# A change to a kernel

A Trainium2 kernel in raw Bass. Each change is traced through the code before it is run; then its result is given, and at the end why.

## The inputs

The reference program's inputs, by name, type and shape:

~~~text
x: float32 [64, 64, 256]
ctx_2048: float32 [64, 64, 256]
mask_BxS2_ff1: float32 [64, 64]
g_xattn: float32 [2]
g_ffn: float32 [2]
L0_xattn_Wq: float32 [64, 64]
L0_xattn_bq: float32 [64]
L0_xattn_Wk: float32 [64, 64]
L0_xattn_bk: float32 [64]
L0_xattn_Wv: float32 [64, 64]
L0_xattn_bv: float32 [64]
L0_xattn_Wo: float32 [64, 64]
L0_xattn_bo: float32 [64]
L0_ffn_router_w: float32 [256, 8]
L0_ffn_gate_proj: float32 [8, 256, 128]
L0_ffn_up_proj: float32 [8, 256, 128]
L0_ffn_down_proj: float32 [8, 128, 256]
L1_xattn_Wq: float32 [256, 256]
L1_xattn_bq: float32 [256]
L1_xattn_Wk: float32 [256, 256]
L1_xattn_bk: float32 [256]
L1_xattn_Wv: float32 [256, 256]
L1_xattn_bv: float32 [256]
L1_xattn_Wqf: float32 [64, 16]
L1_xattn_Wkf: float32 [64, 16]
L1_xattn_Wo: float32 [256, 256]
L1_xattn_bo: float32 [256]
L1_ffn_ln_w: float32 [256]
L1_ffn_ff_ln_w: float32 [256]
L1_ffn_wq: float32 [256, 2048]
L1_ffn_wk: float32 [256, 512]
L1_ffn_wv: float32 [256, 512]
L1_ffn_wo: float32 [2048, 256]
L1_ffn_wg: float32 [256, 16]
L1_ffn_w1: float32 [16, 256, 256]
L1_ffn_w3: float32 [16, 256, 256]
L1_ffn_w2: float32 [16, 256, 256]
~~~

## The kernel

This version passes the check below. Parts that the changes do not touch are left out, as marked.

~~~python
from contextlib import ExitStack
import numpy as np
import concourse.bass as bass
from concourse import mybir
fp32 = mybir.dt.float32
fp32r = mybir.dt.float32r
ALU = mybir.AluOpType
ACT = mybir.ActivationFunctionType
AX = mybir.AxisListType.X
BATCH, SEQ, DIM = 64, 64, 256
ROWS = BATCH * SEQ
PART = 128
TILES = ROWS // PART
# ... lines 14 to 33 left out
MOE_TILES = {"moe0": (16, 16), "moe1": (20, 12)}
def moe_blocks(tiles, experts, top):
    return (tiles * PART * top - experts) // PART + experts
class Ticks:
    def __init__(self):
        self.n = 0
    def one(self):
        self.n += 1
        return 1
class Router:
    def __init__(self, nc, st, name, stage, h, c, EXPERTS, TOP, norm, GRP, slot=None, wk=None, expert=None, rows=None):
        sb = lambda n, s, d=fp32: st.enter_context(nc.sbuf_tensor(f"{name}_r_{n}", s, d))
        sem = lambda n: nc.alloc_semaphore(f"{name}_r_{n}")
        n = MOE_TILES[stage][h]
        self.n, self.h, self.c, self.stage, self.EXPERTS, self.TOP, self.norm, self.GRP = n, h, c, stage, EXPERTS, TOP, norm, GRP
# ... lines 49 to 69 left out
        self.wk = sb("wk", [PART, n, TOP])[:] if wk is None else wk
# ... lines 71 to 79 left out
        self.idx_ready, self.wk_ready, self.expert_ready = sem("idx"), sem("wk"), sem("expert")
# ... lines 81 to 100 left out
    def spread(self, dve, g, row):
        stats, mv, var = self.stats, self.mv, self.var
        for t in range(self.GRP):
            dve.bn_stats(stats[:, t, :], row(self.GRP * g + t)).then_inc(self.stat, self.stat_ticks.one())
        dve.wait_ge(self.stat, self.stat_ticks.n)
        for t in range(self.GRP):
            dve.bn_aggr(mv[:, t, :], stats[:, t, :]).then_inc(self.stat, self.stat_ticks.one())
# ... lines 108 to 111 left out
        else:
            dve.tensor_tensor(var[:], mv[:, :, 0], mv[:, :, 0], ALU.mult).then_inc(self.stat, self.stat_ticks.one())
            dve.wait_ge(self.stat, self.stat_ticks.n)
            dve.tensor_tensor(var[:], var[:], mv[:, :, 1], ALU.add).then_inc(self.stat, self.stat_ticks.one())
# ... lines 116 to 121 left out
    def centre(self, dve, g):
        dve.wait_ge(self.rstd_ready, g + 1)
        past(dve, self.row_ready, self.GRP * g)
        dve.scalar_tensor_tensor(out=self.shift[:], in0=self.mv[:, :, 0], scalar=-1.0, in1=self.rstd[:],
                                 op0=ALU.mult, op1=ALU.mult).then_inc(self.shift_ready, 1)
# ... lines 127 to 165 left out
    def choose(self, dve, first, tiles, graded):
        s = slice(first, first + tiles)
        E, route, ticks, top8, TOP = self.EXPERTS, self.route, self.ticks, self.top8, self.TOP
        dve.wait_ge(self.score_out, graded)
        for t in range(first, first + tiles):
            dve.max(top8[:, t, :], self.score[:, t, 0:E]).then_inc(route, ticks.one())
        dve.wait_ge(route, ticks.n)
        dve.memset(top8[:, s, TOP:8], LOWEST).then_inc(route, ticks.one())
# ... lines 174 to 176 left out
        for t in range(first, first + tiles):
            dve.match_replace(self.left[:, t, :], top8[:, t, :], self.score[:, t, :], MARK).then_inc(route, ticks.one())
        dve.wait_ge(route, ticks.n)
        dve.tensor_tensor(self.picked[:, s, :], self.left[:, s, 0:E], self.score[:, s, 0:E], ALU.not_equal
                          ).then_inc(route, ticks.one())
    def tally(self, dve):
        dve.wait_ge(self.route, self.ticks.n)
        dve.tensor_reduce(self.count[:], self.picked[:].rearrange("p t e -> p e t"), AX, ALU.add).then_inc(self.count_ready, 1)
# ... lines 185 to 197 left out
    def place(self, dve):
# ... lines 199 to 201 left out
        dve.tensor_tensor(above, self.kept[:, 0:E].unsqueeze(2).to_broadcast([PART, E, n]),
                          self.thr[:, 0:n].unsqueeze(1).to_broadcast([PART, E, n]), ALU.is_gt).then_inc(route, ticks.one())
        dve.wait_ge(route, ticks.n)
        dve.tensor_reduce(self.blocks_of[:], above, AX, ALU.add).then_inc(route, ticks.one())
        dve.wait_ge(route, ticks.n)
        dve.tensor_copy(run[0][:, pad:], self.blocks_of[:]).then_inc(route, ticks.one())
        now, d = 0, 1
        while d < E:
            dve.wait_ge(route, ticks.n)
            dve.tensor_tensor(run[1 - now][:, pad:], run[now][:, pad:], run[now][:, pad - d:pad + E - d], ALU.add
                              ).then_inc(route, ticks.one())
            now, d = 1 - now, 2 * d
        self.sums = run[now]
        dve.wait_ge(route, ticks.n)
        dve.tensor_tensor(self.base[:], run[now][:, pad:], self.blocks_of[:], ALU.subtract).then_inc(route, ticks.one())
        dve.tensor_scalar(self.ended[:], run[now][:, pad:], self.order[:], None, ALU.is_le).then_inc(route, ticks.one())
        dve.wait_ge(route, ticks.n)
        dve.tensor_scalar(self.base[:], self.base[:], float(PART), 1.0, ALU.mult, ALU.add).then_inc(route, ticks.one())
        dve.tensor_reduce(self.passed[:], self.ended[:], AX, ALU.add).then_inc(self.passed_ready, 1)
        dve.wait_ge(route, ticks.n)
        dve.tensor_tensor(self.key[:], self.kept[:, E:].rearrange("p (t e) -> p t e", e=E),
                          self.base[:].unsqueeze(1).to_broadcast([PART, n, E]), ALU.add).then_inc(route, ticks.one())
        dve.wait_ge(route, ticks.n)
        dve.tensor_tensor(self.key[:], self.key[:], self.picked[:], ALU.mult).then_inc(route, ticks.one())
        dve.wait_ge(route, ticks.n)
        for t in range(n):
            dve.max(self.top8[:, t, :], self.key[:, t, :]).then_inc(route, ticks.one())
        dve.wait_ge(route, ticks.n)
        dve.tensor_scalar_add(self.slot, self.top8[:, :, 0:self.TOP], -1.0).then_inc(self.idx_ready, 1)
    def limits(self, dve, out, more, done):
        E = self.EXPERTS
        dve.wait_ge(self.route, self.ticks.n)
        dve.tensor_scalar_add(out, self.sums[0:1, self.pad + E - self.TOP:self.pad + E], float(more)).then_inc(done, 1)
# ... lines 235 to 243 left out
    def weigh(self, dve):
        E, n, route, ticks, weight, wsum = self.EXPERTS, self.n, self.route, self.ticks, self.weight, self.wsum
        dve.wait_ge(self.exp_ready, 1)
        dve.tensor_tensor(weight[:], weight[:], self.picked[:], ALU.mult).then_inc(route, ticks.one())
        dve.wait_ge(route, ticks.n)
        dve.tensor_reduce(wsum[:], weight[:], AX, ALU.add).then_inc(route, ticks.one())
        dve.wait_ge(route, ticks.n)
        dve.reciprocal(wsum[:], wsum[:]).then_inc(route, ticks.one())
        dve.wait_ge(route, ticks.n)
        dve.tensor_tensor(weight[:], weight[:], wsum[:].unsqueeze(2).to_broadcast([PART, n, E]), ALU.mult
                          ).then_inc(route, ticks.one())
        dve.wait_ge(route, ticks.n)
        same = self.left[:, :, 0:E]
        for k in range(self.TOP):
            dve.tensor_tensor(same, self.key[:], self.top8[:, :, k:k + 1].to_broadcast([PART, n, E]), ALU.is_equal
                              ).then_inc(route, ticks.one())
            dve.wait_ge(route, ticks.n)
            dve.tensor_tensor(same, same, weight[:], ALU.mult).then_inc(route, ticks.one())
            dve.wait_ge(route, ticks.n)
            dve.tensor_reduce(self.wk[:, :, k], same, AX, ALU.add).then_inc(self.wk_ready, 1)
# ... lines 264 to 267 left out
        to = self.c["moe_rows"][self.h]
# ... lines 269 to 284 left out
    def leave(self, sp):
# ... lines 286 to 288 left out
        sp.dma_start(self.out[1], self.wk).then_inc(self.saved, 16)
# ... lines 290 to 296 left out
def stage_softmax_attention(nc, x_in, x_out, ctx, c):
    HEADS, GROUPS, KC, T, HALF, PAIRS = 16, 4, 8, 256, 2, 8
    SPLIT = 3 * KC
    LOAD, RING, KEEP = 4, 16, 4
# ... lines 301 to 303 left out
    sem = lambda n: nc.alloc_semaphore("soft_" + n)
    with st:
# ... lines 306 to 310 left out
        gate, shift = sb("gate", [PART, 1]), sb("shift", [PART, 1])
# ... lines 312 to 326 left out
        packed, sums = sb("packed", [PART, 2, T]), sb("sums", [PART, 2, T])
        rsum, on = sb("rsum", [PART, T]), sb("on", [PART, 2, T])
# ... lines 329 to 340 left out
        const_in, zeroed, gate_ready, shift_ready = sem("const_in"), sem("zeroed"), sem("gate"), sem("shift")
        ident_ready, rep_init, bias_mm = sem("ident"), sem("rep_init"), sem("bias_mm")
        x_in_s, c_in_s = ([sem(f"{n}{i}") for i in range(RING // LOAD)] for n in ("x", "c"))
# ... lines 344 to 354 left out
        stored = [sem(f"stored{i}") for i in range(KEEP)]
# ... lines 356 to 365 left out
        with nc.Block() as block:
            @block.sync
            def _(sp):
# ... lines 369 to 382 left out
                for i in every:
# ... lines 384 to 396 left out
                    if live(i - 3):
                        sp.wait_ge(xo_ready, i - 2)
                        sp.dma_start(x_out[i - 3], xo[:, (i - 3) % KEEP, :]).then_inc(stored[(i - 3) % KEEP], 16)
# ... lines 400 to 409 left out
                for s in range(KEEP):
                    sp.wait_ge(stored[s], 16 * TILES // KEEP)
# ... lines 412 to 415 left out
            def _(pool):
# ... lines 417 to 426 left out
                for i in every:
# ... lines 428 to 451 left out
                    if live(n):
# ... lines 453 to 456 left out
                        pool.tensor_tensor(roped[:], by_cos[:], by_sin[:], ALU.add).then_inc(roped_ready, 1)
# ... lines 458 to 460 left out
                    if live(t):
                        pool.wait_ge(rsum_ready, t + 1)
                        past(pool, wo_ready, t - 1)
                        pool.tensor_tensor(on[:, t % 2, :], packed[:, t % 2, :], rsum[:], ALU.mult).then_inc(on_ready, 1)
# ... lines 465 to 470 left out
            def _(act):
                act.wait_ge(const_in, 16 * NCONST)
                act.wait_ge(zeroed, 6)
                act.activation(gate[:], cols[:, 6:7], ACT.Tanh).then_inc(gate_ready, 1)
# ... lines 475 to 488 left out
                for i in every:
# ... lines 490 to 501 left out
                    if live(n):
                        act.wait_ge(low_ready, n + 1)
                        past(act, qkrot_ready, n - 1)
                        act.activation(xn[:, n % 2, :], xt[:, n % RING, :], ACT.Identity, bias=low[:], scale=rstd[:]
# ... lines 506 to 536 left out
                    if live(t):
# ... lines 538 to 541 left out
                        act.activation(y[:, t % 2, :], p_x[1][:, 0:T], ACT.Identity, bias=shift[:], scale=gate[:]
                                       ).then_inc(y_ready, 1)
            @block.vector
            def _(dve):
# ... lines 546 to 551 left out
                dve.tensor_scalar(shift[:], p_x[0][:, 7:8], cols[:, 4:5], gate[:], ALU.add, ALU.mult
                                  ).then_inc(shift_ready, 1)
                def rope(n, rotated):
# ... lines 555 to 559 left out
                    for s in range(2):
                        b = 2 * s + int(rotated)
                        dve.scalar_tensor_tensor(out=out[:, s * T:(s + 1) * T], in0=p_x[1][:, s * T:(s + 1) * T],
                                                 scalar=cols[:, b:b + 1], in1=table[:, s * T:(s + 1) * T],
                                                 op0=ALU.add, op1=ALU.mult).then_inc(done, 1)
# ... lines 565 to 576 left out
                for i in every:
                    new = i + 5
                    maxima(i, 0)
                    if live(new):
                        dve.wait_ge(x_in_s[new // LOAD % 4], 16 * (new // RING + 1))
                        dve.bn_stats(stats[:], xt[:, new % RING, :]).then_inc(stats_ready, 1)
# ... lines 583 to 596 left out
                    if live(new):
                        dve.wait_ge(rstd_ready, new + 1)
                        dve.scalar_tensor_tensor(out=low[:], in0=mv[:, 0:1], scalar=-1.0, in1=rstd[:],
                                                 op0=ALU.mult, op1=ALU.mult).then_inc(low_ready, 1)
# ... lines 601 to 614 left out
                    if live(t):
                        dve.wait_ge(pack_in[t % 2], PACK * (t // 2 + 1))
                        past(dve, on_ready, t)
                        dve.reciprocal(rsum[:], sums[:, t % 2, :]).then_inc(rsum_ready, 1)
            @block.tensor
            def _(pe):
# ... lines 621 to 663 left out
                def project(n, rotated):
# ... lines 665 to 669 left out
                    else:
                        pe.wait_ge(xn_ready, n + 1)
                        pe.wait_ge(c_in_s[n // LOAD % 4], 16 * (n // RING + 1))
# ... lines 673 to 675 left out
                    pe.matmul(p_x[1][:, T:2 * T], w_in[:, 2 + r, :], ct[:, n % RING, :], start=True, stop=True
                              ).then_inc(qkrot_ready if rotated else qk_ready, 1)
                for i in every:
# ... lines 679 to 690 left out
                    past(pe, vaug_ready, min(v, TILES))
                    past(pe, peak_ready, min(n, TILES))
# ... lines 693 to 704 left out
                    if live(v):
                        for sc in range(HALF):
                            mm = pe.matmul(p_x[0][:, sc * PART:(sc + 1) * PART],
                                           ct[:, v % RING, sc * PART:(sc + 1) * PART], w_in[:, 4, :], start=True, stop=True)
# ... lines 709 to 714 left out
                    if live(t):
                        pe.wait_ge(on_ready, t + 1)
                        past(pe, sin_done, 2 * min(i + 5, TILES))
# ... lines 718 to 720 left out
                    if routed(i - 5) or i in (RANK, RANK + 1):
                        past(pe, vaug_ready, min(i + 4, TILES))
                        past(pe, peak_ready, min(i + 2, TILES))
# ... lines 724 to 767 left out
def experts(nc, name, x_in, x_out, w_gate, w_up, w_down, c, EXPERTS, HIDDEN, TOP, norm, skip=None, then=None):
    KC = DIM // PART
    MC = HIDDEN // PART
    COUNT = MOE_TILES[name]
    EVERY = 2
    SUMS = 3 * KC // MC
    STORE_LAG, LOAD_LAG = 4, 5
    PARTS = len(COUNT)
    FIRST = [sum(COUNT[:h]) for h in range(PARTS)]
    tiles_of = lambda h: range(FIRST[h], FIRST[h] + COUNT[h])
    NEW = COUNT[1]
    GRP = 4
    GROUPS = NEW // GRP
    BLOCKS = [moe_blocks(n, EXPERTS, TOP) for n in COUNT]
    START = [sum(BLOCKS[:h]) for h in range(PARTS)]
    ALL = sum(BLOCKS)
# ... lines 784 to 787 left out
    HELD = 3 if then is None else 12
    AHEAD = MC == 1
    st = ExitStack()
    sem = lambda n: nc.alloc_semaphore(f"{name}_{n}")
    xs_rows = c["moe_rows"]
    ys_rows = [nc.dram_tensor(f"{name}_ys_rows", (SLOTS[0], DIM), fp32, kind="Internal").ap(), c["moe_ys"][0:SLOTS[1], :]]
    with st:
        def sb(n, s, d=fp32, of=st):
            return of.enter_context(nc.sbuf_tensor(f"{name}_{n}", s, d))
        own = st
        if then is not None:
            own = ExitStack()
            with ExitStack() as early:
                sb("first", [PART, LinearEarly.WEND], of=early)
                yg, xd = sb("yg", [PART, HELD, TOP, DIM], of=early), sb("xd", [PART, SUMS, DIM], of=early)
            ahead = then(nc, st)
        wk, slot_id = sb("wk", [PART, TILES, TOP]), sb("slot_id", [PART, TILES, TOP], U32)
        w_hi, w_lo = (sb(n, [PART, EXPERTS, KC, W2], fp32r, own) for n in ("w_hi", "w_lo"))
        if then is None:
# ... lines 807 to 810 left out
            yg, xd = sb("yg", [PART, HELD, TOP, DIM]), sb("xd", [PART, SUMS, DIM])
            filled = max(RAWS * KC * W2, (NEW + GRP) * DIM) - (HELD * TOP + SUMS) * DIM
# ... lines 813 to 817 left out
        if then is not None:
# ... lines 819 to 823 left out
        sk = sb("sk", [PART, SUMS, DIM]) if norm == "rms" else None
        ident = sb("ident", [PART, PART], of=own)
        g_col, gate = sb("g_col", [PART, 1], of=own), sb("gate", [PART, 1], of=own)
        expert_of, until = sb("expert_of", [1, ALL], U32, own), sb("until", [1, TOP], U32, own)
        spare = sb("spare", [1, 4], of=own)
        new = slice(FIRST[1], TILES)
        route = Router(nc, own, name, name, 1, c, EXPERTS, TOP, norm, GRP, slot_id[:, new, :], wk[:, new, :], expert_of[:, START[1]:], x_new)
        bank = lambda n: own.enter_context(nc.psum_tensor(f"{name}_{n}", [PART, CHUNK], fp32))
        p_t, p_gu, p_at, p_y = ([bank(f"{n}{i}") for i in range(2)] for n in ("pt", "pgu", "pat", "py"))
        const_in, gate_ready, table_in = sem("const_in"), sem("gate"), sem("table")
        x_in_s = [sem(f"x{g}") for g in range(GROUPS)]
        raw_in = [sem(f"raw{i}") for i in range(RAWS)]
        whi_ready, wlo_ready, gated, until_ready = sem("whi"), sem("wlo"), sem("gated"), sem("until")
        down_in = [sem(f"down{e}") for e in range(EXPERTS)]
        xs_in = [sem(f"xs{i}") for i in range(3)]
        xt_mm, xhi_ready, xlo_ready = sem("xt_mm"), sem("xhi"), sem("xlo")
        gu_mm, silu_ready, act_ready = sem("gu_mm"), sem("silu"), sem("act")
# ... lines 841 to 852 stand in the diff
        RANK = CHOOSE + 3 * GROUPS
        PLACE, MAP, WEIGH = RANK + 1, RANK + 3, RANK + 5
        if then is not None:
            own.close()
            linear = LinearAttention(ahead, st)
        LATE = FIRST[1]
        def written(eng, blocks):
            for i in range(3):
                eng.wait_ge(ys_out[i], 16 * ((blocks - i + 2) // 3))
        def combined_behind(b):
            t, rest = divmod(b - START[1] - 6, EVERY)
            return t if rest == 0 and 0 <= t < COUNT[0] and b < ALL else None
        with nc.Block() as block:
            @block.sync
            def _(sp):
# ... lines 868 to 877 left out
                    if b == START[1]:
                        sp.wait_ge(route.sent, 16 * NEW * TOP)
                    past(sp, xt_mm, b - 2)
                    sp.dma_start(xs[:, b % 3, :], xs_rows[h][n * PART:(n + 1) * PART]).then_inc(xs_in[b % 3], 16)
                def load_sum(t):
                    past(sp, stored[t % SUMS], 16 * (t // SUMS))
                    sp.dma_start(xd[:, t % SUMS, :], x_in[t]).then_inc(xd_in[t % SUMS], 16)
                    if norm == "rms":
# ... lines 886 to 892 stand in the diff
                            sp.wait_ge(stored[i], 16 * ((t - i) // SUMS + 1))
                def prepare(b):
                    if b in range(2, 2 + 2 * ahead.PIECES, 2):
                        ahead.load_weights(sp, b // 2 - 1)
                    if b == 12:
                        ahead.load_consts(sp)
                    for n in range(2):
                        if b == 13 + 2 * n:
# ... lines 901 to 904 left out
                def load_new(g):
                    at_ = FIRST[1] + GRP * g
                    sp.dma_start(x_new[:, GRP * g:GRP * (g + 1), :], x_in[at_:at_ + GRP].rearrange("t p d -> p t d")
                                 ).then_inc(x_in_s[g], 16)
                for b in range(-3, ALL):
                    if b + 3 < EXPERTS:
                        load_w(b + 3)
                    if b + 3 < ALL:
                        load_rows(b + 3)
                    if b + 3 < EXPERTS:
                        load_down(b + 3)
                    if AHEAD and b + 3 < GROUPS:
                        load_new(b + 3)
                    if not AHEAD and b + 3 == EXPERTS:
                        sp.wait_ge(wlo_ready, EXPERTS)
                        for g in range(GROUPS):
                            load_new(g)
                    if b == START[1]:
# ... lines 923 to 929 stand in the diff
                        store_sum(t)
                    if then is not None:
                        prepare(b - START[1])
                behind = [t for t in (combined_behind(b) for b in range(ALL)) if t is not None]
# ... lines 934 to 950 stand in the diff
            @block.gpsimd
            def _(pool):
                route.clear(pool)
                for g in range(GROUPS):
                    route.root(pool, g)
                if then is not None:
                    ahead.clear(pool)
                def gather(t, k):
                    apart = then is None and t >= FIRST[1]
                    if not apart:
                        past(pool, final, t - HELD + 1)
                    h = int(t >= FIRST[1])
                    pool.indirect_dma_start(
# ... lines 964 to 970 stand in the diff
                written(pool, START[1])
                for t in tiles_of(0):
                    for k in range(TOP):
                        if AHEAD:
                            pool.wait_ge(y_ready, START[1] + TOP * t + k)
                        gather(t, k)
                if then is not None:
                    ahead.root(pool, 0)
                    written(pool, ALL)
                    for t in tiles_of(1):
# ... lines 981 to 988 left out
                for k in reversed(range(TOP)):
                    stored_to = pool.value_load(until[0:1, TOP - 1 - k:TOP - k], min_val=START[1] + 4, max_val=ALL + 3)
                    pool.wait_ge(y_ready, stored_to)
                    pool.tensor_tensor(spare[0:1, 0:1], route.half_neg[0:1, 0:1], route.half_neg[0:1, 0:1], ALU.add).then_inc(reached, 1)
                    pool.wait_ge(reached, TOP - k)
                    for t in tiles_of(1):
                        gather(t, k)
            @block.scalar
            def _(act):
# ... lines 998 to 1000 left out
                for dst, src in zip((slot_id[:, 0:COUNT[0], :], wk[:, 0:COUNT[0], :], expert_of[:, 0:BLOCKS[0]]), c[name + "_tables"]):
# ... lines 1002 to 1004 left out
                act.activation(gate[:], g_col[:], ACT.Tanh).then_inc(gate_ready, 1)
# ... lines 1006 to 1029 left out
                for b in range(-2, ALL + 2):
                    if b + 2 < EXPERTS:
                        high(b + 2)
                    if b + 2 < ALL:
# ... lines 1034 to 1037 left out
                    if 0 <= b + 1 < ALL:
# ... lines 1039 to 1042 left out
                    if 0 <= b < ALL:
# ... lines 1044 to 1054 left out
                    if then is not None and b - START[1] in range(16, 16 + 2 * ahead.PIECES, 2):
                        ahead.high(act, (b - START[1] - 16) // 2)
                if then is not None:
                    linear.scalar(act, lambda: written(act, ALL))
            @block.vector
            def _(dve):
                sums = Ticks()
                def low(e):
                    for k in range(KC):
                        dve.wait_ge(whi_ready, KC * e + k + 1)
                        if norm == "layer":
                            op = dve.tensor_tensor(w_lo[:, e, k, :], raw[:, e % RAWS, k, :], w_hi[:, e, k, :].bitcast(fp32), ALU.subtract)
                        else:
                            op = dve.scalar_tensor_tensor(out=w_lo[:, e, k, :], in0=raw[:, e % RAWS, k, :], scalar=route.norm_w[:, k:k + 1],
                                                          in1=w_hi[:, e, k, :].bitcast(fp32), op0=ALU.mult, op1=ALU.subtract)
                    op.then_inc(wlo_ready, 1)
                route.prepare(dve)
                def routing(b):
# ... lines 1073 to 1084 left out
                        route.place(dve)
                        route.limits(dve, until[:], START[1] + 3, until_ready)
                    if b == WEIGH:
                        route.weigh(dve)
                        if norm == "layer":
                            dve.wait_ge(route.wk_ready, TOP)
                            dve.tensor_scalar(wk[:], wk[:], gate[:], None, ALU.mult).then_inc(gated, 1)
                            dve.wait_ge(gated, 1)
# ... lines 1093 to 1099 stand in the diff
                    for k in range(TOP):
                        past(dve, added, sums.n if k else 0)
                        op = dve.scalar_tensor_tensor(out=row, in0=taken(t, k), scalar=wk[:, t, k:k + 1], in1=row,
                                                      op0=ALU.mult, op1=ALU.add)
                        if norm == "layer" and k == TOP - 1:
                            op.then_inc(final, 1)
                        else:
                            op.then_inc(added, sums.one())
                    if norm == "rms":
                        dve.wait_ge(added, sums.n)
                        dve.scalar_tensor_tensor(out=row, in0=row, scalar=gate[:], in1=sk[:, t % SUMS, :],
                                                 op0=ALU.mult, op1=ALU.add).then_inc(final, 1)
                dve.wait_ge(table_in, 48)
                dve.wait_ge(gate_ready, 1)
                for b in range(-2, ALL + 1):
                    if b + 2 < EXPERTS:
                        low(b + 2)
                    if b + 2 < ALL:
# ... lines 1118 to 1121 left out
                    if 0 <= b + 1 < ALL:
                        dve.wait_ge(silu_ready, b + 2)
                        past(dve, at_mm, b)
                        dve.tensor_tensor(act_f[:, (b + 1) % 2, :], silu[:, (b + 1) % 2, :],
                                          p_gu[(b + 1) % 2][:, HIDDEN:W2], ALU.mult).then_inc(act_ready, 1)
# ... lines 1127 to 1132 left out
                    t = combined_behind(b)
                    if t is not None:
                        combine(t)
                    if then is not None and b - START[1] in range(17, 17 + 2 * ahead.PIECES, 2):
                        ahead.low(dve, (b - START[1] - 17) // 2)
                    if then is not None and b == ALL - 8:
                        ahead.statistics(dve, 0)
                    if then is not None and b == ALL - 2:
                        ahead.normalise(dve, 0)
                if then is not None:
                    linear.vector(dve, lambda n: combine(LATE + n) if LATE + n < TILES else None)
                    return
# ... lines 1145 to 1152 stand in the diff
                pe.wait_ge(table_in, 48)
                def routing(b):
                    bank = p_y[b % 2]
                    for i in range(2):
                        g = behind(b, TURN + i)
                        if g is not None:
                            past(pe, y_ready, b - 1)
                            route.turn(pe, GRP * g + 2 * i, 2, bank, ident[:])
# ... lines 1161 to 1189 left out
                def up(b, e):
# ... lines 1191 to 1195 left out
                    for k in range(KC):
                        hi, lo = (w[:, bass.ds(e, 1), k, :].rearrange("p a h -> p (a h)") for w in (w_hi, w_lo))
# ... lines 1198 to 1220 left out
                for b in range(-2, ALL + 1):
                    if b + 2 < ALL:
                        turn_rows(b + 2)
                    if 0 <= b + 1 < ALL:
# ... lines 1225 to 1230 left out
                    if 0 <= b < ALL:
# ... lines 1232 to 1235 left out
                if then is not None:
                    pe.wait_ge(y_ready, ALL)
# ... lines 1238 to 1250 left out
class LinearEarly:
    KC, TPC, HEADS, HC, F = 2, CHUNK // PART, 16, 16, 64
    PAIRS, HALF = HEADS // 2, 4
    E = HC + 1
    WQ, WK, WV, WFQ, WFK, WEND = 0, 512, 1024, 1536, 2048, 2560
    PIECES = 5
    def __init__(self, nc, st, x_in, x_out, ctx, c):
        sb = lambda n, s, d=fp32: st.enter_context(nc.sbuf_tensor(f"la_{n}", s, d))
        sem = lambda n: nc.alloc_semaphore(f"la_{n}")
        KC, TPC, PAIRS, WEND, E = self.KC, self.TPC, self.PAIRS, self.WEND, self.E
        self.nc, self.x_in, self.x_out, self.ctx, self.c = nc, x_in, x_out, ctx, c
        self.held_w = c["held_w"] = sb("held_w", [PART, HELD_W])
        self.w_hi, self.w_lo = (sb(n, [PART, WEND], fp32r) for n in ("w_hi", "w_lo"))
        self.w_out = sb("w_out", [PART, KC, DIM])
        self.ident, self.cols, self.mask = sb("ident", [PART, PART]), sb("cols", [PART, 8]), sb("mask", [PART, TILES])
# ... lines 1266 to 1286 left out
    def load(self, sp, n, k):
        src = (self.x_in, self.ctx)[k]
# ... lines 1289 to 1293 left out
    def low(self, dve, i):
        dve.wait_ge(self.whi_ready, i + 1)
        dve.tensor_tensor(self.w_lo[:, self.part(i)], self.held_w[:, self.part(i)], self.w_hi[:, self.part(i)].bitcast(fp32), ALU.subtract
# ... lines 1297 to 1317 left out
    def normalise(self, dve, n):
        dve.wait_ge(self.rstd_ready, n + 1)
        past(dve, self.t_ready, self.TPC * n)
        for t in range(self.TPC):
            dve.tensor_scalar(self.hn[:, t, :], self.rows[:, n % 2, 0, t, :], self.mv[:, t, 0:1], self.rstd[:, t:t + 1],
                              ALU.subtract, ALU.mult).then_inc(self.hn_ready, 1)
class LinearAttention:
    def __init__(self, early, st):
        nc, x_in, x_out, c = early.nc, early.x_in, early.x_out, early.c
        KC, TPC, HEADS, HC, F, E = early.KC, early.TPC, early.HEADS, early.HC, early.F, early.E
        PAIRS, HALF = early.PAIRS, early.HALF
        WQ, WK, WV, WFQ, WFK = early.WQ, early.WK, early.WV, early.WFQ, early.WFK
        held_w, w_hi, w_lo, w_out = early.held_w, early.w_hi, early.w_lo, early.w_out
# ... lines 1331 to 1334 left out
        sem = lambda n: nc.alloc_semaphore(f"la_{n}")
        t_hi, t_lo = (sb(n, [PART, 2, 2, KC, CHUNK], fp32r) for n in ("t_hi", "t_lo"))
        gate = sb("gate", [PART, 1])
# ... lines 1338 to 1341 left out
        on, o_t = sb("on", [PART, 2, DIM]), sb("o_t", [PART, 2, DIM])
# ... lines 1343 to 1346 left out
        gate_ready = sem("gate")
# ... lines 1348 to 1355 left out
        stored = [sem(f"stored{i}") for i in range(2)]
# ... lines 1357 to 1370 left out
        def sync(sp, beside, landed):
            for ch in steps:
                if ch.n == 1:
                    landed(TILES - 1)
# ... lines 1375 to 1382 left out
                for t in range(TPC):
# ... lines 1384 to 1386 left out
                    if r.live:
                        sp.dma_start(xr[:, r.slot, :], x_in[r.n]).then_inc(xr_s[r.slot], 16)
                        sp.wait_ge(xo_ready, r.n + 1)
                        sp.dma_start(x_out[r.n], xo[:, r.slot, :]).then_inc(stored[r.slot], 16)
            for s in range(2):
                sp.wait_ge(stored[s], 16 * TILES // 2)
            sp.wait_ge(next_in, 16 * 4)
        def scalar(act, finished):
            act.wait_ge(const_in, 16 * 6)
            act.activation(gate[:], cols[:, 4:5], ACT.Tanh).then_inc(gate_ready, 1)
# ... lines 1397 to 1427 left out
        def vector(dve, beside):
# ... lines 1429 to 1431 left out
            for ch in steps:
                new = ch.plus(1)
                for t in range(TPC):
                    now, r1, r2, r4 = Row(ch, t), Row(ch, t - 1), Row(ch, t - 2), Row(ch, t - 4)
                    for half in range(2):
                        if now.live:
                            dve.wait_ge(kf_mm, 2 * now.n + half + 1)
                            past(dve, kv_mm, 2 * (now.n - 1))
                            dve.tensor_scalar(kf[:, now.slot, half * CHUNK:(half + 1) * CHUNK], p_k[:], 0.0,
                                              mask[:, bass.ds(now.n, 1)], ALU.max, ALU.mult).then_inc(kf_ready, 1)
# ... lines 1442 to 1448 left out
                        if now.live and half == 0:
                            dve.wait_ge(v_mm, now.n + 1)
                            for b in range(2):
                                p = slice(64 * b, 64 * b + 64)
                                dve.tensor_tensor(vb[p, now.slot, :, :, b, 0:HC],
                                                  p_v[p, 0:DIM].rearrange("p (a h e) -> p a h e", a=PAIRS, h=2),
                                                  bv[p].rearrange("p (a h e) -> p a h e", a=PAIRS, h=2), ALU.add
# ... lines 1456 to 1467 left out
                        for m in due(t, half, *QK) if live(new) else ():
                            dve.wait_ge(qkhi_ready, 4 * new.n + m + 1)
                            dve.scalar_tensor_tensor(out=qk_lo[:, new.slot, m, :], in0=p_p[m % 2][:],
                                                     scalar=cols[:, m:m + 1],
                                                     in1=qk_hi[:, new.slot, m, :].bitcast(fp32),
                                                     op0=ALU.add, op1=ALU.subtract).then_inc(qklo_ready, 1)
                        if r4.live and half == 1:
                            dve.wait_ge(y_mm, r4.n + 1)
                            past(dve, stored[r4.slot], 16 * r4.turn)
                            past(dve, xo_ready, r4.n)
                            dve.tensor_tensor(y[:], p_y[:, DIM:2 * DIM], bo[:], ALU.add).then_inc(y_ready, 1)
                            dve.wait_ge(y_ready, r4.n + 1)
                            dve.wait_ge(xr_s[r4.slot], 16 * (r4.turn + 1))
                            dve.scalar_tensor_tensor(out=xo[:, r4.slot, :], in0=y[:], scalar=gate[:],
                                                     in1=xr[:, r4.slot, :], op0=ALU.mult, op1=ALU.add).then_inc(xo_ready, 1)
                        if r2.live:
# ... lines 1484 to 1487 left out
                            sums = p_q[:, 0:HALF * 2 * E].rearrange("p (a h e) -> p a h e", a=HALF, h=2)
                            dve.tensor_scalar_add(den[:], sums[:, :, :, HC], 1e-8).then_inc(den_ready, 1)
# ... lines 1490 to 1492 left out
                            dve.tensor_tensor(on[:, r2.slot, half * PART:(half + 1) * PART].rearrange("p (a h e) -> p a h e", a=HALF, h=2),
                                              sums[:, :, :, 0:HC], rden[:].unsqueeze(3).to_broadcast([PART, HALF, 2, HC]),
                                              ALU.mult).then_inc(on_ready, 1)
# ... lines 1496 to 1603 left out
def _layout_linear_attention(a):
    f = np.float32
    wq, wk, wv, wo = (np.asarray(a[f"L1_xattn_W{n}"]) for n in "qkvo")
# ... lines 1607 to 1623 left out
QHEADS, KVHEADS, HD, RQ = 32, 8, 64, 4
def stage_causal_attention(nc, x_in, z_out, c):
    KC, PAIRS, TPC, M5 = 2, 4, CHUNK // PART, RQ + 1
    PIECE = 1024
    ZB = 3
    WQ, WK, WV, WO, WEND = 0, 4096, 5120, 6144, 10240
# ... lines 1630 to 1635 left out
    sem = lambda n: nc.alloc_semaphore(f"ca_{n}")
    with st:
# ... lines 1638 to 1641 left out
        w_hi, w_lo = (sb(n, [PART, WEND], fp32r) for n in ("w_hi", "w_lo"))
# ... lines 1643 to 1652 left out
        top, sums, rsum = (sb(n, [PART, 16]) for n in ("top", "sums", "rsum"))
# ... lines 1654 to 1674 left out
        stored = [sem(f"stored{i}") for i in range(2)]
# ... lines 1676 to 1681 left out
        def scaled(n):
            out, at = [], n * PIECE
            while at < (n + 1) * PIECE:
                if at < WK:
                    k, end = divmod(at - WQ, QHEADS * HD)[0], (at // (QHEADS * HD) + 1) * QHEADS * HD
                elif at < WO:
                    k, end = (at - WK) // (KVHEADS * HD) % KC, (at // (KVHEADS * HD) + 1) * KVHEADS * HD
                else:
                    k, end = None, WEND
                end = min(end, (n + 1) * PIECE)
# ... lines 1692 to 1713 left out
        with nc.Block() as block:
            @block.sync
            def _(sp):
                def load_x(ch):
                    if ch >= ZB:
                        for h in range(2):
                            sp.wait_ge(stored[h], 16 * (ch - ZB + 1))
# ... lines 1721 to 1729 left out
                for n in steps:
# ... lines 1731 to 1744 left out
                    if summed(n) is not None:
                        old, h = summed(n)
                        sp.wait_ge(zn_ready, 2 * old + h + 1)
                        sp.dma_start(z_out[old * TPC + 2 * h:old * TPC + 2 * h + 2].rearrange("t p d -> p t d"),
                                     z[:, old % ZB, 2 * h:2 * h + 2, :]).then_inc(stored[h], 16)
# ... lines 1750 to 1753 left out
                for h in range(2):
                    sp.wait_ge(stored[h], 16 * CHUNKS)
                route.finish(sp)
            @block.gpsimd
            def _(pool):
# ... lines 1759 to 1764 left out
                def add(u, m):
                    p = M5 * u + m
                    pool.wait_ge(cos_done, p + 1)
                    pool.wait_ge(sin_done, p + 1)
                    pool.tensor_tensor(qk[:, u % 2, m, :], qk[:, u % 2, m, :], q_swap[:, p % 2, :], ALU.add
                                       ).then_inc(qk_ready, 1)
# ... lines 1771 to 1795 left out
            def _(act):
# ... lines 1797 to 1873 left out
            def _(dve):
                dve.wait_ge(const_in, 16 * NCONST)
                dve.tensor_tensor(twice_r[:].rearrange("p (h k) -> p h k", h=2),
                                  ident[:, 0:SEQ].unsqueeze(1).to_broadcast([PART, 2, SEQ]),
                                  ident[:, SEQ:PART].unsqueeze(1).to_broadcast([PART, 2, SEQ]), ALU.add).then_inc(const_r, 1)
# ... lines 1879 to 1891 left out
                def statistics(ch, norm):
# ... lines 1893 to 1904 left out
                    if norm == 2:
                        dve.tensor_tensor(var_eps[:], mv[:, :, 0], mv[:, :, 0], ALU.mult).then_inc(square, 1)
                        dve.wait_ge(square, 2 * ch + 1)
                        dve.tensor_tensor(var_eps[:], var_eps[:], var, ALU.add).then_inc(square, 1)
# ... lines 1909 to 1911 left out
                def normalise(ch):
                    dve.wait_ge(rstd_ready, 2 * ch + 1)
                    for t in range(TPC):
                        rows = z[:, ch % ZB, t, :]
                        dve.tensor_scalar(rows, rows, mv[:, t, 0:1], rstd[:, t:t + 1],
                                          ALU.subtract, ALU.mult).then_inc(z_ready, 1)
                def rope(u, m, swapped_halves):
# ... lines 1919 to 1928 left out
                    dve.tensor_tensor(out.rearrange("p (b s) -> p b s", s=SEQ), src.rearrange("p (b s) -> p b s", s=SEQ),
                                      tab[int(m == RQ)][:].unsqueeze(1).to_broadcast([PART, CHUNK // SEQ, SEQ]),
                                      ALU.mult).then_inc(done, 1)
                for n in steps:
# ... lines 1933 to 1955 left out
                    if live(n):
                        dve.wait_ge(prob_ready, n + 1)
                        dve.tensor_reduce(sums[:], groups(sm[:, n % 2, :]), AX, ALU.add).then_inc(sum_ready, 1)
                        dve.wait_ge(sum_ready, n + 1)
                        past(dve, pn_ready, n)
                        dve.reciprocal(rsum[:], sums[:]).then_inc(rsum_ready, 1)
# ... lines 1962 to 2006 left out
            def _(pe):
# ... lines 2008 to 2172 left out
def _layout_causal_attention(a):
# ... lines 2174 to 2181 left out
    wq, wk, wv, wo = (np.asarray(a[f"L1_ffn_w{n}"]) for n in "qkvo")
# ... lines 2183 to 2189 left out
def stage_experts(nc, name, x_in, x_out, w_gate, w_up, w_down, c, EXPERTS, HIDDEN, TOP, norm, skip=None):
# ... lines 2191 to 2230 left out
~~~

## The check

Each version is built for the chip and then run in the instruction-level simulator with its race detector on. The run must end, and the outputs must be finite and agree with the reference within bounds. A version can fail by a data race, a semaphore race, a deadlock, NaN or inf, wrong values, a read of memory that it has not written, or a refusal by the build. The simulator fills memory that was never written with NaN and refuses most reads of bytes that still belong to an earlier tile.

## Change 1, to the kernel above

~~~diff
--- before.py
+++ after.py
@@ -841,12 +841,17 @@
         at_mm, at_ready, y_mm, y_ready = sem("at_mm"), sem("at"), sem("y_mm"), sem("y")
         ys_out = [sem(f"ys{i}") for i in range(3)]
         yg_in = [sem(f"yg{i}") for i in range(HELD)]
-        late_in = [sem(f"late{i}") for i in range(COUNT[1])] if then is None else None
+        late_x = [sem(f"late_x{i}") for i in range(COUNT[1])] if then is None else None
+        late_in = [[sem(f"late{i}_{k}") for k in range(TOP)] for i in range(COUNT[1])] if then is None else None
         reached = sem("reached")
         xd_in = [sem(f"xd{i}") for i in range(SUMS)]
         added, final = sem("added"), sem("final")
         stored = [sem(f"stored{i}") for i in range(SUMS)]
         late_rows = [w_hi[:, t, :, :].bitcast(fp32).rearrange("p c (n d) -> p (c n) d", d=DIM) for t in range(COUNT[1])] if then is None else None
+        late_sums = [w_lo[:, t, 0, 0:DIM].bitcast(fp32) for t in range(COUNT[1])] if then is None else None
+        late_skip = [w_lo[:, t, 1, 0:DIM].bitcast(fp32) for t in range(COUNT[1])] if then is None else None
+        RING = FIRST[1] if then is None else TILES
+        sum_of = lambda t: late_sums[t - FIRST[1]] if t >= RING else xd[:, t % SUMS, :]
         taken = lambda t, k: late_rows[t - FIRST[1]][:, k, :] if then is None and t >= FIRST[1] else yg[:, t % HELD, k, :]
         behind = lambda b, first: next((g for g in range(GROUPS) if b == first + 3 * g), None)
         MEASURE, SCALE, TURN, GRADE, CHOOSE = ((-2 if AHEAD else EXPERTS - 1) + i for i in (0, 1, 2, 4, 5))
@@ -886,7 +891,7 @@
                         sp.dma_start(sk[:, t % SUMS, :], skip[t]).then_inc(xd_in[t % SUMS], 16)
                 def store_sum(t):
                     sp.wait_ge(final, t + 1)
-                    sp.dma_start(x_out[t], xd[:, t % SUMS, :]).then_inc(stored[t % SUMS], 16)
+                    sp.dma_start(x_out[t], sum_of(t)).then_inc(stored[t % SUMS], 16)
                 def landed(t):
                     for i in range(SUMS):
                         if t >= i:
@@ -923,7 +928,7 @@
                         for t in range(SUMS):
                             load_sum(t)
                     t = combined_behind(b - LOAD_LAG)
-                    if t is not None and t + SUMS < TILES:
+                    if t is not None and t + SUMS < RING:
                         load_sum(t + SUMS)
                     t = combined_behind(b - STORE_LAG)
                     if t is not None:
@@ -934,17 +939,21 @@
                 for t in behind:
                     if t not in [combined_behind(b - STORE_LAG) for b in range(ALL)]:
                         store_sum(t)
-                    if t not in [combined_behind(b - LOAD_LAG) for b in range(ALL)] and t + SUMS < TILES:
+                    if t not in [combined_behind(b - LOAD_LAG) for b in range(ALL)] and t + SUMS < RING:
                         load_sum(t + SUMS)
                 def last_sum(n):
                     t = LATE + n
                     if t < TILES:
                         store_sum(t)
-                        if t + SUMS < TILES:
+                        if t + SUMS < RING:
                             load_sum(t + SUMS)
                 if then is not None:
                     linear.sync(sp, last_sum, landed)
                 else:
+                    sp.wait_ge(reached, 1)
+                    for t in tiles_of(1):
+                        sp.dma_start(sum_of(t), x_in[t]).then_inc(late_x[t - FIRST[1]], 16)
+                        sp.dma_start(late_skip[t - FIRST[1]], skip[t]).then_inc(late_x[t - FIRST[1]], 16)
                     for n in range(COUNT[1]):
                         last_sum(n)
                 landed(TILES - 1)
@@ -964,7 +973,7 @@
                         out=taken(t, k), out_offset=None, in_=ys_rows[h],
                         in_offset=bass.IndirectOffsetOnAxis(ap=slot_id[:, t, k:k + 1], axis=0),
                         bounds_check=SLOTS[h] - 1, oob_is_err=False
-                    ).then_inc(late_in[t - FIRST[1]] if apart else yg_in[t % HELD], 16)
+                    ).then_inc(late_in[t - FIRST[1]][k] if apart else yg_in[t % HELD], 16)
                 route.send(pool, 0, NEW * TOP, (y_ready, PLACE, START[1] - PLACE - 4))
                 pool.wait_ge(table_in, 48)
                 pool.wait_ge(route.sent, 16 * NEW * TOP)
@@ -1093,7 +1102,8 @@
                 def combine(t):
                     dve.wait_ge(xd_in[t % SUMS], (32 if norm == "rms" else 16) * (t // SUMS + 1))
                     if then is None and t >= FIRST[1]:
-                        dve.wait_ge(late_in[t - FIRST[1]], 16 * TOP)
+                        for k in range(TOP):
+                            dve.wait_ge(late_in[t - FIRST[1]][k], 16)
                     else:
                         dve.wait_ge(yg_in[t % HELD], 16 * TOP * (t // HELD + 1))
                     row = xd[:, t % SUMS, :]
@@ -1145,8 +1155,24 @@
                 for n in range(ALL - 3, ALL):
                     dve.wait_ge(ys_out[n % 3], 16 * (n // 3 + 1))
                     dve.memset(spare[0:1, 1 + n % 3:2 + n % 3], 0.0).then_inc(y_ready, 1)
-                for t in tiles_of(1):
-                    combine(t)
+                def add(t, k):
+                    dve.wait_ge(late_in[t - FIRST[1]][k], 16)
+                    if k == TOP - 1:
+                        dve.wait_ge(late_x[t - FIRST[1]], 32)
+                    else:
+                        dve.wait_ge(added, sums.n - COUNT[1] + 1)
+                    dve.scalar_tensor_tensor(out=sum_of(t), in0=taken(t, k), scalar=wk[:, t, k:k + 1], in1=sum_of(t),
+                                             op0=ALU.mult, op1=ALU.add).then_inc(added, sums.one())
+                def end(t, newer):
+                    dve.wait_ge(added, sums.n - newer)
+                    dve.scalar_tensor_tensor(out=sum_of(t), in0=sum_of(t), scalar=gate[:], in1=late_skip[t - FIRST[1]],
+                                             op0=ALU.mult, op1=ALU.add).then_inc(final, 1)
+                for k in reversed(range(TOP)):
+                    for t in tiles_of(1):
+                        add(t, k)
+                        if k == 0 and t > FIRST[1]:
+                            end(t - 1, 1)
+                end(TILES - 1, 0)
             @block.tensor
             def _(pe):
                 pe.wait_ge(const_in, 32)
~~~

### Trace

1. Hunks in order.
 - Setup: `late_in` becomes a list per tile and k; new `late_x`, `late_sums`, `late_skip` (views of `w_lo`), `RING` and `sum_of`.
 - `store_sum`: its source becomes `sum_of(t)`.
 - SP tail: a wait on `reached`, then two loads per late tile.
 - `gather`: increments `late_in[...][k]`.
 - `combine`: its late branch waits per k.
 - Vector tail: `combine(t)` over the late tiles becomes `add`/`end`, k outermost and descending.

2. Which stage runs the new code? It is guarded by `then is None`. With `LATE = FIRST[1]`, the stage with `COUNT = (20, 12)` has late tiles 20..31 and `RING` 20. With `then` set, `RING` is 32, so `sum_of(t)` never reaches `late_sums` (None there) and always gives the `xd` row. That path keeps its old text. The new tail needs `skip`; `sk` and the second `xd_in` load of the "rms" form suggest the layer that uses it. The call itself is left out.

3. Are the new views legal? `w_lo` is `[PART, EXPERTS, KC, W2]` in fp32r. `w_lo[:, t, 0, 0:DIM]` takes 256 elements of the first chunk, and `late_skip` takes the second, `KC` being 2. W2 spans gate and up, `HIDDEN:W2` being the up half, so for HIDDEN of at least 128 it holds 256. `late_rows` already splits the same width by `d=DIM`. All operands start at partition 0, 4-byte elements, in SBUF. The two SBUF inputs of each vector instruction start in one quadrant. No SBUF is added.

4. Are the semaphores too many? Twelve become 12 + 12·TOP. The Trainium skill gives 256 per NeuronCore. How the stages release or reuse theirs is in left-out lines, so no total can be formed. This stays a residual risk.

5. Can SP overwrite `w_lo` while TensorE still reads it? The pool program runs k = TOP-1 first: it loads `until[0:1, 0:1]`, does `pool.wait_ge(y_ready, stored_to)`, then an add with `.then_inc(reached, 1)`. `limits` sets that limit to `sums` at expert E-TOP plus START[1]+3. So the blocks of experts 0..E-TOP of the second half are finished and stored. Blocks still running use higher experts. `late_rows` writes `w_hi[:, t]` for t in 0..11 right after that same point, and `up` reads `w_hi` and `w_lo` at one index e, `for w in (w_hi, w_lo)`. The cells `w_lo[:, 0..11]` are therefore finished with whenever `w_hi[:, 0..11]` are; the condition is that 11 is at most E-TOP, with E not printed. SP waits `reached` 1, whose only increments come from the pool add behind the `y_ready` wait. The order is carried from TensorE through `y_ready`.

6. Are the earlier vector writes to `w_lo` before SP's DMA? `low(e)` signals `wlo_ready` during the first trips. The vector engine is strict FIFO by the Trainium skill, and `act_ready` of much later blocks comes behind those writes; those blocks feed the y results counted by `y_ready`. Ordered.

7. Late loads: each tile issues two DMAs, `sum_of(t)` from `x_in[t]` and `late_skip` from `skip[t]`, each +16 on its own `late_x`. `add` at k = TOP-1 waits for 32, the full count of both. `end` comes later on the vector queue, so the skip row has landed too. Nobody reads those bytes before. Closed by `dve.wait_ge(late_x[t - FIRST[1]], 32)`.

8. Gathers: one indirect DMA per (t, k), +16 on one semaphore; `add` waits 16. No intermediate count is used, so no other DMA can meet the wait.

9. Is the wait `added, sums.n - COUNT[1] + 1` off by one? Let B adds precede the tail. k = TOP-1 makes ordinals B+1 (t=20) to B+12 (t=31). At t=20, k=TOP-2, `sums.n` = B+12, so the wait is B+1: exactly that tile's previous add. At t=25 in that pass, `sums.n` = B+17, wait B+6, the ordinal of t=25. At t=31, `sums.n` = B+23, wait B+12. `end` does not touch `added`, so the k=0 pass keeps the spacing. All increments come from one FIFO engine, so the count names a fixed add.

10. `end(t-1, 1)` follows `add(t, 0)`: `sums.n` includes add t, so waiting for `sums.n - 1` covers add t-1. For the last, `end(31, 0)` waits for everything. With t=20 skipped by `t > FIRST[1]`, the ends run 20, 21, ..., 31, each once.

11. Does `final` still mean tile t? `combine` in the block loop gives 20 increments for tiles 0..19; `end` gives the 21st for tile 20 up to the 32nd for tile 31. `store_sum` waits `final, t + 1`. Matches.

12. The ring: the loads now stop at tile 19, and `combine` only waits for t below 20, since `combined_behind` returns t < COUNT[0]. The `xd_in` counts for those are unchanged. Late stores go out on `stored[t % SUMS]` with no wait between two of them. Could one fill another's wait? The intermediate waits in `load_sum` are all before the late stores in SP's program; afterwards only `landed(31)` waits, for 16·((31-i)//SUMS+1), the total of all stores on that slot. Only the full sum meets it.

13. Is there a cycle? SP reaches `reached` 1 after issuing all row loads and the first-half stores. Pool reaches its add after first-half gathers, gated on `final` from the block loop, and on `y_ready`; neither needs the late loads. The vector memsets for the last three `y_ready` increments precede every `add`, and wait on `ys_out` only. The pool gathers run TOP-1 to 0, the order in which `add` consumes them. No cycle.

14. `wk` of late tiles is written by `weigh` many blocks earlier, on the vector queue; whether a direct wait sits in lines 264-267 is left out. Intervening round trips through other engines, such as `silu_ready` after later `act_ready` increments, separate the two. The value is unchanged: x plus the weighted rows, times gate, plus skip; only the order of additions changes.

15. Weighing: no fault follows from the printed lines. The riskiest access is SP's write into `w_lo` while later blocks still compute; `sp.wait_ge(reached, 1)` closes it, together with the equal indices of `w_hi` and `w_lo`. What remains is the semaphore total, the size of E, lines 264-267 and any builder check on fp32 writes into an fp32r tensor, all outside the printed lines. The forecast is a pass.

Verdict before the run: it passes the check (chance of passing: 77 in 100).

### Result

The version passed the check. It also gave the right result on a Trainium2 chip.

## Why change 1 passed

A near version failed with a semaphore race:

~~~text
SemaphoreRace: DVE (I-42013) waits for semaphore $187 moe1_late0 >= 16, which can be met by Pool (I-38108) (incremented it to 16) and also by Pool (I-38252) (incremented it to 64): on hardware the wait may pass after either.
~~~

From that version to this one:

~~~diff
--- before.py
+++ after.py
@@ -843,5 +843,5 @@
         yg_in = [sem(f"yg{i}") for i in range(HELD)]
         late_x = [sem(f"late_x{i}") for i in range(COUNT[1])] if then is None else None
-        late_in = [sem(f"late{i}") for i in range(COUNT[1])] if then is None else None
+        late_in = [[sem(f"late{i}_{k}") for k in range(TOP)] for i in range(COUNT[1])] if then is None else None
         reached = sem("reached")
         xd_in = [sem(f"xd{i}") for i in range(SUMS)]
@@ -974,5 +974,5 @@
                         in_offset=bass.IndirectOffsetOnAxis(ap=slot_id[:, t, k:k + 1], axis=0),
                         bounds_check=SLOTS[h] - 1, oob_is_err=False
-                    ).then_inc(late_in[t - FIRST[1]] if apart else yg_in[t % HELD], 16)
+                    ).then_inc(late_in[t - FIRST[1]][k] if apart else yg_in[t % HELD], 16)
                 route.send(pool, 0, NEW * TOP, (y_ready, PLACE, START[1] - PLACE - 4))
                 pool.wait_ge(table_in, 48)
@@ -1103,5 +1103,6 @@
                     dve.wait_ge(xd_in[t % SUMS], (32 if norm == "rms" else 16) * (t // SUMS + 1))
                     if then is None and t >= FIRST[1]:
-                        dve.wait_ge(late_in[t - FIRST[1]], 16 * TOP)
+                        for k in range(TOP):
+                            dve.wait_ge(late_in[t - FIRST[1]][k], 16)
                     else:
                         dve.wait_ge(yg_in[t % HELD], 16 * TOP * (t // HELD + 1))
@@ -1156,5 +1157,5 @@
                     dve.memset(spare[0:1, 1 + n % 3:2 + n % 3], 0.0).then_inc(y_ready, 1)
                 def add(t, k):
-                    dve.wait_ge(late_in[t - FIRST[1]], 16 * (TOP - k))
+                    dve.wait_ge(late_in[t - FIRST[1]][k], 16)
                     if k == TOP - 1:
                         dve.wait_ge(late_x[t - FIRST[1]], 32)
~~~

The easiest place to break was the completion count of the late gathers. For one late tile the gathers for k from `TOP - 1` down to 0 are separate indirect DMAs. Between the passes Pool waits for `y_ready` and `reached`, never for an earlier gather, so several can be in flight together.

The near version put all of them on one `late_in` per tile and waited `16 * (TOP - k)`. Its message shows the first such wait: `moe1_late0 >= 16` can be met by the Pool instruction that brought the count to 16 and also by the one that brought it to 64, four increments of 16. The wait does not name the gather whose row `taken(t, k)` is read next.

The rule is on the Trainium skill's DMA page: a DMA's +16 is made of separate +1 writes from engines that finish independently, and nothing orders DMAs across those engines. With two in flight on one semaphore, an intermediate count does not say whose data has landed.

The passing version gives each (t, k) its own semaphore, through `late_in[t - FIRST[1]][k] if apart` in `gather` and `dve.wait_ge(late_in[t - FIRST[1]][k], 16)` in `add`. Each receives only one 16, so the wait means that row. Harm from the near version on a chip is possible; no chip run of it is shown.

The trace in hindsight. The forecast was right. Step 8 decided it: one gather and one 16 for each (t, k).

Step 12 is false where it says late stores go out "with no wait between two of them": each `store_sum` first does `sp.wait_ge(final, t + 1)`. What is absent is a wait on `stored`, so its conclusion stands.

Step 9 recounts correctly: B+1, B+6 and B+12.

Step 2 guessed the stage; the name `moe1_late0` confirms it. Steps 4, 5 and 14 leaned on unprinted parts: the semaphore total, the size of E and lines 264-267. The pass settles for this build that the semaphores fit and that the fp32 views of `w_lo` are accepted, and the checker found no race there. The chip result was right too.

To carry over. When a wait for all of a buffer's DMAs is split into waits for each, check that no wait relies on an intermediate count of a semaphore shared by DMAs in flight together. A separate semaphore for each awaited DMA makes 16 mean that transfer.
